# A change to a kernel

A Trainium2 kernel in raw Bass. Each change is traced through the code before it is run; then its result is given, and at the end why.

## The inputs

From the reference program:

~~~python
kernel_name = 'mk_adaln_d1_jaxref_r4_21b4d1'
~~~

The reference program's inputs, by name, type and shape:

~~~text
L0_attn_x: float32 [1, 4096, 512]
L0_attn_w_qkv: float32 [512, 1536]
L0_attn_w_out: float32 [512, 512]
L0_attn_ln_scale: float32 [32]
L0_attn_ln_bias: float32 [32]
L0_ffn_w_gate: float32 [512, 2048]
L0_ffn_w_up: float32 [512, 2048]
L0_ffn_w_down: float32 [2048, 512]
L0_c: float32 [1, 512]
L0_wmod: float32 [512, 3072]
~~~

## The kernel

This version passes the check below. Parts that the changes do not touch are left out, as marked.

~~~python
from contextlib import ExitStack
import numpy as np
import concourse.bass as bass
from concourse import mybir
F32 = mybir.dt.float32
F32R = mybir.dt.float32r
BF16 = mybir.dt.bfloat16
F16 = mybir.dt.float16
I32 = mybir.dt.int32
ALU = mybir.AluOpType
ACT = mybir.ActivationFunctionType
AX = mybir.AxisListType
RMAX = bass.bass_isa.ReduceOp.max
P = 128
N = 4096
E = 512
H = 16
D = E // H
# ... lines 19 to 21 left out
CHUNK = 512
NCH = N // CHUNK
BPC = CHUNK // P
HPG = P // D
NG = H // HPG
EPS = 1e-5
START = 1
ROPE_BASE = 10000.0
def setup_phase(nc, keep, ins):
    with ExitStack() as ctx:
        sb = lambda name, shape, dt=F32: ctx.enter_context(nc.sbuf_tensor(name, shape, dt))
        sem = lambda name: ctx.enter_context(nc.semaphore(name))
# ... lines 34 to 43 left out
        mod_ps = [ctx.enter_context(nc.psum_tensor(f"mod_ps{s}", [P, E], F32)) for s in range(6)]
# ... lines 45 to 83 left out
        def _(pe):
            pe.wait_ge(wide_done, 1)
            for s in range(6):
                pe.wait_ge(wmod_loaded[s], 16)
                for k in range(KT):
                    mm = pe.matmul(mod_ps[s][:, :], silu_wide[:, k, :], wmod[:, k, s * E:(s + 1) * E],
                                   start=(k == 0), stop=(k == KT - 1))
                mm.then_inc(mod_summed, 1)
        @block.vector
        def _(dve):
            dve.memset(keep["eps"][:, :], EPS)
            dve.wait_ge(ident_ready, 1)
            for n, s in enumerate((0, 1, 3, 4)):
# ... lines 97 to 102 left out
            for n, (s, gate) in enumerate(((2, gate_a), (5, gate_b))):
# ... lines 104 to 113 left out
def projection_phase(nc, keep, ins, qk_scr, v_scr):
    with ExitStack() as ctx:
        sb = lambda name, shape, dt=F32: ctx.enter_context(nc.sbuf_tensor(name, shape, dt))
        pb = lambda name, shape: ctx.enter_context(nc.psum_tensor(name, shape, F32))
        sem = lambda name: ctx.enter_context(nc.semaphore(name))
# ... lines 119 to 121 left out
        HALF = D // 2
# ... lines 123 to 185 left out
        def live(t):
            return not isinstance(t, int) or 0 <= t < NB
        def steps(eng, step):
            for s in range(FIRST, PEELED):
                step(s, s % 2)
            with eng.Fori(0, (NB - 2 - PEELED) // 2) as i:
# ... lines 192 to 195 left out
        def wait(eng, s, value):
            if not isinstance(value, int) or value > 0:
                eng.wait_ge(s, value)
# ... lines 199 to 202 left out
        def _(sp):
            def step(s, par):
# ... lines 205 to 208 left out
                if isinstance(s, int) and s == -1:
# ... lines 210 to 229 left out
        def _(pe):
            def step(s, par):
                if live(s + 1):
# ... lines 233 to 235 left out
                    for k in range(KT):
                        mm = pe.transpose(xT_ps[:, k, :], xn[1 - par][:, k * P:(k + 1) * P], ident[:, :])
                    mm.then_inc(xT_ready, 1)
                if live(s - 3):
# ... lines 240 to 242 left out
                    for c in range(QK // P):
                        mm = pe.transpose(qkT_ps[:, c * P:(c + 1) * P], qkn[:, c * HPG:(c + 1) * HPG, :], ident[:, :])
                    mm.then_inc(turned, 1)
                if live(s):
                    wait(pe, hT_ready, s + 1)
                    wait(pe, parts_ready, s - 1)
                    if isinstance(s, int) and s == 0:
                        pe.wait_ge(wqkv_loaded, KT * 16)
                    for c in range(2):
                        for k in range(KT):
                            mm = pe.matmul(qk_ps[par][:, c * H:(c + 1) * H, :], hT[par][:, k, :],
                                           wqkv[:, k, c * E:(c + 1) * E], start=(k == 0), stop=(k == KT - 1))
                    mm.then_inc(qk_summed, 1)
                    wait(pe, v_ready, s)
                    for k in range(KT):
                        mm = pe.matmul(v_ps[:, :], hT[par][:, k, :], wqkv[:, k, 2 * E:3 * E],
                                       start=(k == 0), stop=(k == KT - 1))
                    mm.then_inc(v_summed, 1)
            steps(pe, step)
        @block.vector
        def _(dve):
            def step(s, par):
# ... lines 265 to 300 left out
                if live(s + 2):
                    wait(dve, xn_ready, s + 2)
                    dve.sem_inc(aggregate_open, 1)
# ... lines 304 to 308 left out
                if live(s + 2):
                    t = s + 2
                    wait(dve, xstd_done, t + 1)
                    dve.reciprocal(x_rstd[:, :], x_std[:, :]).then_inc(xrstd_done, 1)
                if live(s - 2):
                    t = s - 2
                    wait(dve, hrstd_ready, t + 1)
                    wait(dve, turned, t)
                    dve.tensor_tensor(qkn[:, :, :], cent[par][:, :, :],
                                      hrstd[:, :].unsqueeze(2).broadcast_to([P, QKH, D]), ALU.mult).then_inc(qkn_ready, 1)
                if live(s + 2):
                    t = s + 2
                    wait(dve, xrstd_done, t + 1)
                    wait(dve, xT_ready, t - 1)
                    dve.tensor_scalar(xn[par][:, :], x_in[par][:, :], x_mv[:, 0:1], x_rstd[:, :],
                                      ALU.subtract, ALU.mult).then_inc(xn_ready, 1)
                if live(s - 1):
                    t = s - 1
                    wait(dve, rot_ready, t + 1)
                    dve.tensor_reduce(hsum[:, :], rot[:, :, :], AX.X, ALU.add).then_inc(hsum_done, 1)
                    wait(dve, hsum_done, t + 1)
                    wait(dve, cent_ready, t)
                    dve.tensor_scalar(hmean[:, :], hsum[:, :], 1.0 / D, None, ALU.mult).then_inc(hmean_ready, 1)
            steps(dve, step)
        @block.scalar
        def _(act):
            def step(s, par):
                odd = 1 - par
                if live(s - 2):
                    t = s - 2
                    wait(act, cent_ready, t + 1)
                    wait(act, hvar_ready, t)
                    act.activation(csq[:, :, :], cent[par][:, :, :], ACT.Square).then_inc(csq_ready, 1)
                if live(s - 3):
                    t = s - 3
                    wait(act, turned, t + 1)
                    wait(act, round_ready, t)
                    wait(act, rest_ready, t)
                    act.activation(qkT[:, :], qkT_ps[:, :], ACT.Identity, bias=keep["qk_bias"][:, :],
                                   scale=keep["qk_scale"][:, :]).then_inc(qkT_ready, 1)
                if live(s - 1):
                    t = s - 1
                    wait(act, v_summed, t + 1)
                    wait(act, v_stored[odd], dmas(t, odd))
                    act.activation(v_out[odd][:, :], v_ps[:, :], ACT.Copy).then_inc(v_ready, 1)
                if live(s - 2):
                    t = s - 2
                    wait(act, hvar_ready, t + 1)
                    act.activation(hstd[:, :], hvar[:, :], ACT.Sqrt, bias=eps[:, :], scale=1.0 / D).then_inc(hstd_ready, 1)
                if live(s + 2):
                    t = s + 2
                    wait(act, xstat_done, t * 2 + 2)
                    act.activation(x_std[:, :], x_mv[:, 1:2], ACT.Sqrt, bias=eps[:, :]).then_inc(xstd_done, 1)
            steps(act, step)
        @block.gpsimd
        def _(pool):
            def step(s, par):
                odd = 1 - par
                if live(s - 1):
                    t = s - 1
                    wait(pool, parts_ready, t + 1)
                    wait(pool, hsum_done, t)
                    wait(pool, cent_ready, t)
                    pool.tensor_tensor(rot[:, :, :], rot_cos[:, :, :], rot_sin[:, :, :], ALU.add).then_inc(rot_ready, 1)
                if live(s - 3):
                    t = s - 3
                    wait(pool, round_ready, t + 1)
                    wait(pool, rest_stored[odd], dmas(t, odd))
                    pool.tensor_tensor(qk_rest[odd][:, :, :].rearrange("p c n -> p (c n)"), qkT[:, :],
                                       qk_round[odd][:, :, :].rearrange("p c n -> p (c n)").bitcast(F32),
                                       ALU.subtract).then_inc(rest_ready, 1)
                if live(s - 1):
                    t = s - 1
                    wait(pool, hmean_ready, t + 1)
                    wait(pool, qkn_ready, t - 1)
                    wait(pool, csq_ready, t - 1)
                    pool.tensor_tensor(cent[odd][:, :, :], rot[:, :, :],
                                       hmean[:, :].unsqueeze(2).broadcast_to([P, QKH, D]), ALU.subtract).then_inc(cent_ready, 1)
            steps(pool, step)
def attention_phase(nc, keep, ins, qk_scr, v_scr, att_scr):
# ... lines 389 to 395 stand in the diff
        HALVES = HPG // PAIR
        PIECES = 4
        PIECE = CHUNK // PIECES
        APART = 3
        k_stack = sb("k_stack", [P, HPG, N], F32R)
        v_grp = sb("v_grp", [P, NB, P])
        q_stack = [sb(f"q_stack{i}", [P, HPG, CHUNK], F32R) for i in range(QBUF)]
        squares = [sb(f"squares{i}", [P, PAIR, CHUNK]) for i in range(SQBUF)]
        powers = [sb(f"powers{i}", [P, PAIR, CHUNK]) for i in range(POWBUF)]
        sums = [sb(f"sums{i}", [P, PAIR, CHUNK]) for i in range(SUMBUF)]
        ones = sb("ones", [P, D])
        inv_den = sb("inv_den", [P, CHUNK])
        att = [sb(f"att{i}", [P, CHUNK]) for i in range(2)]
        weights = sb("weights", [P, KT, E])
        piece_max = sb("piece_max", [P, 3, NG * PIECES])
        own_max = sb("own_max", [P, 6])
        score_ps = [ctx.enter_context(nc.psum_tensor(f"score_ps{i}", [P, PAIR, CHUNK], F32)) for i in range(2)]
        num_ps = [ctx.enter_context(nc.psum_tensor(f"num_ps{i}", [P, CHUNK], F32)) for i in range(2)]
        den_ps = [ctx.enter_context(nc.psum_tensor(f"den_ps{i}", [P, CHUNK], F32)) for i in range(2)]
        k_loaded = [sem(f"k_loaded{c}") for c in range(NCH)]
        q_loaded = [sem(f"q_loaded{i}") for i in range(QBUF)]
        kv_free = sem("kv_free")
        q_free = sem("q_free")
        ones_ready = sem("ones_ready")
        scores_ready = sem("scores_ready")
        squares_ready = sem("squares_ready")
        masked_ready = sem("masked_ready")
        select_open = sem("select_open")
        dma_open = sem("dma_open")
        dve_powers = sem("dve_powers")
        act_powers = sem("act_powers")
        step_used = sem("step_used")
        sums_ready = sem("sums_ready")
        sums_used = sem("sums_used")
        inverse_ready = sem("inverse_ready")
        att_ready = sem("att_ready")
        att_stored = [sem(f"att_stored{i}") for i in range(2)]
        weights_loaded = sem("weights_loaded")
        surveyed = sem("surveyed")
        own_ready = sem("own_ready")
        sizes_ready = sem("sizes_ready")
        steps = [(j, i) for j in range(NCH) for i in range(BPC * (j + 1))]
        S = len(steps)
        U = HALVES * S
        diagonals = [u for u in range(U) if steps[u // HALVES][1] >= BPC * steps[u // HALVES][0]]
        chunk_end = [max(st for st in range(S) if steps[st][0] == j) for j in range(NCH)]
        last_use = {max(st for st in range(S) if steps[st][1] == BPC * c + BPC - 1): c for c in range(NCH)}
        pair_starts = [st for st, (j, i) in enumerate(steps) if i < BPC * j and i % 2 == 0 and i // 2 % 4 != 3]
        adds = [(st, half) for st in pair_starts for half in range(HALVES)]
        summed = {HALVES * (st + second) + half: n for n, (st, half) in enumerate(adds) for second in range(2)}
        by_act = [u for u in range(U) if u not in diagonals and u % 8 == 7]
        by_dve = [u for u in range(U) if u not in by_act]
        AP, DP, A = len(by_act), len(by_dve), len(adds)
        def den_items(s):
            direct = [("powers", s - WEIGH_LAG)] if s >= WEIGH_LAG and HALVES * (s - WEIGH_LAG) not in summed else []
            return direct + [("sum", st) for st in pair_starts if st + 1 + WEIGH_LAG + SUM_LAG == s]
        den_order = [[item for s in range(S + WEIGH_LAG) for item in den_items(s) if steps[item[1]][0] == j] for j in range(NCH)]
        def first_query(u):
            j, i = steps[u // HALVES]
# ... lines 455 to 469 stand in the diff
        att_dst = att_scr.rearrange("(g p) n -> g p n", g=NG)
        quarters = [ins[w].rearrange("(k p) (g n) -> g p k n", p=P, g=NG) for w in ("w_gate", "w_up")]
        quarters.append(ins["w_down"].rearrange("(g k p) n -> g p k n", p=P, g=NG))
        SURVEY_AT = (90, 150, 210)
        Q_PARTS = (0, 0, 1, 1)
        K_PARTS = (0, 1, 0, 1)
        KV_DMAS = len(K_PARTS) + 1
# ... lines 477 to 501 stand in the diff
                j, i = steps[st]
                n0 = first_query(u)
                if i == 0 and half == 0:
# ... lines 505 to 523 stand in the diff
                    for h in range(PAIR):
                        hh = half * PAIR + h
                        mm = pe.matmul(num_ps[j % 2][hh * D:(hh + 1) * D, n0:], v_grp[:, i, hh * D:(hh + 1) * D],
                                       powers[u % POWBUF][:, h, n0:], start=(i == 0), stop=(st == chunk_end[j]))
                        if hh == 0 and st in chunk_end:
                            mm.then_inc(q_free, 1)
                if HALVES * st in summed:
                    mm.then_inc(step_used, 1)
            def denominators(g, item):
                kind, st = item
                j = steps[st][0]
                n0 = first_query(HALVES * st)
                for hh in range(HPG):
                    half, h = hh // PAIR, hh % PAIR
                    if kind == "powers":
                        src = powers[(HALVES * st + half) % POWBUF]
                    else:
                        n = adds.index((st, half))
                        src = sums[n % SUMBUF]
                        if h == 0:
                            pe.wait_ge(sums_ready, g * A + (n + 1))
                    mm = pe.matmul(den_ps[j % 2][hh * D:(hh + 1) * D, n0:], ones[:, :], src[:, h, n0:],
# ... lines 546 to 588 stand in the diff
                                   pattern=[[0, PAIR], [1, P]], channel_multiplier=-1).then_inc(masked_ready, 1)
# ... lines 590 to 647 stand in the diff
                    for j in range(NCH):
# ... lines 649 to 662 stand in the diff
                dve.tensor_reduce(own_max[:, t:t + 1], src, axis=AX.X, op=ALU.max, apply_absolute_value=True).then_inc(own_ready, 1)
def mlp_phase(nc, keep, ins, att_scr, out):
    with ExitStack() as ctx:
        sb = lambda name, shape, dt=F32: ctx.enter_context(nc.sbuf_tensor(name, shape, dt))
        sem = lambda name: ctx.enter_context(nc.semaphore(name))
        ident, cols, eps, sizes = keep["ident"], keep["cols"], keep["eps"], keep["sizes"]
        PL = 4
        IC = INNER // (PL * P)
        KI = INNER // P
        PARTS = 2
        HALF = KT // 2
        FIRST_BANKS = (2, 3)
        LAST_BANKS = (0, 1)
        BANKS = FIRST_BANKS + LAST_BANKS
        PRODUCTS = ((0, 0), (0, 1), (1, 0))
        PPC = IC * PL
        TINY = 2.0 ** -30
        EXPONENT = 0x7F800000
        w_out = sb("w_out", [P, KT, E])
        w_gate = sb("w_gate", [P, PARTS, KT, IC, PL, P], F16)
        w_up = sb("w_up", [P, PARTS, KT, IC, PL, P], F16)
        w_down = sb("w_down", [P, PARTS, KI, E], F16)
        staged = [sb(f"staged{i}", [P, HALF, PL * P]) for i in range(2)]
        feed = sb("feed", [P, NG * CHUNK])
        att = feed[:, :].rearrange("p (g n) -> p g n", g=NG)
        xn = feed[:, :].rearrange("p (b e) -> p b e", b=BPC)
        x_mid = [sb(f"x_mid{i}", [P, BPC, E]) for i in range(2)]
        stats = sb("stats", [P, BPC, 6])
        mv = sb("mv", [P, BPC, 2])
        std = sb("std", [P, BPC])
        rstd = sb("rstd", [P, BPC])
        turned = sb("turned", [P, CHUNK])
        hT = [sb(f"hT_mid{i}", [P, PARTS, KT, CHUNK], F16) for i in range(2)]
        silu = [sb(f"silu{i}", [P, CHUNK]) for i in range(2)]
        hid = [sb(f"hid{i}", [P, PL, CHUNK]) for i in range(2)]
        size = sb("size", [P, PL, CHUNK])
        early = sb("early", [P, 3, CHUNK], BF16)
        late = sb("late", [P, 3, CHUNK], BF16)
        score = sb("score", [P, PL, CHUNK], BF16)
        kept = sb("kept", [P, PARTS, PL, CHUNK], F16)
        bound = sb("bound", [P, 4])
        power = sb("power", [P, 4])
        inverse = sb("inverse", [P, 4])
        scale = sb("scale", [P, 4])
        root = sb("root", [P, 2])
        kept_scale = sb("kept_scale", [P, 1])
        unscale = sb("unscale", [P, 3])
        shift_b = sb("shift_b", [P, KT])
        scale_b = sb("scale_b", [P, KT])
        ring = [ctx.enter_context(nc.psum_tensor(f"ring{i}", [P, E], F32)) for i in range(4)]
        y_ps = [ctx.enter_context(nc.psum_tensor(f"y_ps{i}", [P, E], F32)) for i in range(BPC)]
        w_out_loaded = sem("w_out_loaded")
        w_out_gated = sem("w_out_gated")
        staged_loaded = [sem(f"staged_loaded{i}") for i in range(2)]
        down_gated = sem("down_gated")
        w_high = sem("w_high")
        w_rest = sem("w_rest")
        scale_step = sem("scale_step")
        att_loaded = sem("att_loaded")
        x_loaded = [sem(f"xr_loaded{i}") for i in range(2)]
        projected = sem("projected")
        mid_ready = sem("mid_ready")
        stat_step = sem("stat_step")
        norm_open = sem("norm_open")
        std_ready = sem("std_ready")
        rstd_ready = sem("rstd_ready")
        xn_ready = sem("xnm_ready")
        xT_ready = sem("xTm_ready")
        turned_ready = sem("turned_ready")
        high_ready = sem("high_ready")
        hT_ready = sem("hTm_ready")
        pair_ready = sem("pair_ready")
        silu_ready = sem("silu_ready")
        hid_ready = sem("hid_ready")
        size_ready = sem("size_ready")
        early_ready = sem("early_ready")
        late_ready = sem("late_ready")
        part_ready = sem("part_ready")
        score_ready = sem("score_ready")
        select_ready = sem("select_ready")
# ... lines 743 to 761 left out
        def chunks(eng, chunk):
            chunk(0, 0)
            with eng.Fori(0, (NCH - 2) // 2) as i:
                for b in range(2):
                    chunk(i * 2 + (1 + b), 1 - b)
            chunk(NCH - 1, (NCH - 1) % 2)
        def last(c):
            return isinstance(c, int) and c == NCH - 1
        def wait(eng, s, value):
            if not isinstance(value, int) or value > 0:
                eng.wait_ge(s, value)
# ... lines 773 to 776 left out
        def _(sp):
# ... lines 778 to 784 left out
            def chunk(c, par):
                if not (isinstance(c, int) and c == 0):
# ... lines 787 to 791 left out
            sp.wait_ge(out_ready, NCH * BPC)
            sp.dma_start(out_v[NCH - 1], x_mid[(NCH - 1) % 2][:, :, :]).then_inc(out_stored[(NCH - 1) % 2], 16)
            for par in range(2):
                sp.wait_ge(out_stored[par], NCH // 2 * 16)
        @block.gpsimd
        def _(pool):
            for n, (kind, i, h) in enumerate(STAGES):
# ... lines 799 to 803 left out
        def _(pe):
            def project(c, banks):
                wait(pe, att_loaded, (c + 1) * 16)
                for b in banks:
                    if b == banks[0]:
                        wait(pe, hid_ready, (c - 1) * PPC + (2 * PL + 2 if banks == FIRST_BANKS else 2 * PL + 3))
                    for k in range(NG):
                        mm = pe.matmul(ring[b][:, :], att[:, k, b * P:(b + 1) * P], w_out[:, k, :],
                                       start=(k == 0), stop=(k == NG - 1))
                    mm.then_inc(projected, 1)
            def turn(c, banks):
                wait(pe, xn_ready, c * BPC + BPC)
                for k in banks:
                    if k == banks[0]:
                        wait(pe, hid_ready, (c - 1) * PPC + (3 * PL + 2 if banks == FIRST_BANKS else 3 * PL + 3))
                    for b in range(BPC):
                        mm = pe.transpose(ring[k][:, b * P:(b + 1) * P], xn[:, b, k * P:(k + 1) * P], ident[:, :])
                    mm.then_inc(xT_ready, 1)
            def gate_up(c, par, n):
                i, a = n // PL, n % PL
                if isinstance(c, int) and c == 0 and a == 0:
# ... lines 825 to 834 left out
                for w, bank in ((w_gate, ring[2 * (n % 2)]), (w_up, ring[2 * (n % 2) + 1])):
                    for k in range(KT):
                        for m, (wp, hp) in enumerate(PRODUCTS):
                            mm = pe.matmul(bank[:, :], w[:, wp, k, i, a, :], hT[par][:, hp, k, :],
                                           start=(k == 0 and m == 0), stop=(k == KT - 1 and m == 2))
                mm.then_inc(pair_ready, 1)
            def down(c, i):
                if isinstance(c, int) and c == 0:
# ... lines 843 to 847 left out
                for b in range(BPC):
                    for a in range(PL):
                        for m, (kp, wp) in enumerate(PRODUCTS):
                            mm = pe.matmul(y_ps[b][:, :], kept[:, kp, a, b * P:(b + 1) * P],
                                           w_down[:, wp, i * PL + a, :], start=(i == 0 and a == 0 and m == 0),
                                           stop=(i == IC - 1 and a == PL - 1 and m == 2))
                    if b < BPC - 1:
                        if i == IC - 1:
                            mm.then_inc(y_ready, 1)
                    elif i < IC - 1:
                        mm.then_inc(down_done, 1)
                    else:
                        mm.then_inc(y_ready, 1)
            pe.wait_ge(w_out_gated, 1)
            project(0, BANKS)
            turn(0, BANKS)
            def chunk(c, par):
                for i in range(IC):
# ... lines 866 to 869 left out
                    if i == 3 and not last(c):
                        turn(c + 1, FIRST_BANKS)
                    if i > 0:
                        down(c, i - 1)
                    elif not (isinstance(c, int) and c == 0):
# ... lines 875 to 877 left out
                    if i == 3 and not last(c):
                        turn(c + 1, LAST_BANKS)
                    gate_up(c, par, i * PL + PL - 1)
            chunks(pe, chunk)
            down(NCH - 1, IC - 1)
        @block.scalar
        def _(act):
            def high(n):
                kind, i, h = STAGES[n]
                if kind == "down":
                    act.wait_ge(down_gated, 2 * i + h + 1)
                    at = i * PL + h * HALF
                    act.activation(w_down[:, 0, at:at + HALF, :], staged[n % 2][:, :, :], ACT.Copy).then_inc(w_high, 1)
# ... lines 891 to 921 left out
            def chunk(c, par):
                for i in range(IC):
                    for a in range(PL):
# ... lines 925 to 932 left out
                        elif a == 0 and not (isinstance(c, int) and c == 0):
                            kept_parts(c - 1, IC - 1)
                        if a == PL - 2 and isinstance(c, int) and c == 0:
# ... lines 936 to 940 left out
            kept_parts(NCH - 1, IC - 1)
        @block.vector
        def _(dve):
# ... lines 944 to 970 left out
            def rest(n):
                kind, i, h = STAGES[n]
                dve.wait_ge(staged_loaded[n % 2], (n // 2 + 1) * 16)
                if kind == "down":
# ... lines 975 to 978 left out
                    at = i * PL + h * HALF
                    dve.wait_ge(w_high, n + 1)
                    dve.tensor_tensor(w_down[:, 1, at:at + HALF, :], staged[n % 2][:, :, :],
                                      w_down[:, 0, at:at + HALF, :], ALU.subtract).then_inc(w_rest, 1)
# ... lines 983 to 991 left out
            def norm(c, par):
                wait(dve, x_loaded[par], dmas(c, par) + 16)
                for n, b in enumerate(BANKS):
# ... lines 995 to 999 left out
                dve.sem_inc(norm_open, 1)
# ... lines 1001 to 1008 left out
            def modulate(c, par):
                for n, k in enumerate(BANKS):
# ... lines 1011 to 1047 left out
            def select(c, i):
# ... lines 1049 to 1051 left out
                for a, (test, least) in enumerate(((ALU.is_ge, 2.0), (ALU.is_ge, 1.0), (ALU.is_ge, 0.0), (ALU.is_le, 1.0))):
# ... lines 1053 to 1071 left out
            def chunk(c, par):
                for i in range(IC):
# ... lines 1074 to 1076 left out
                    elif not (isinstance(c, int) and c == 0):
# ... lines 1078 to 1081 left out
                    if isinstance(c, int) and c == 0:
# ... lines 1083 to 1093 left out
            select(NCH - 1, IC - 1)
            add(NCH - 1, (NCH - 1) % 2)
# ... lines 1096 to 1138 left out
~~~

## The check

Each version is built for the chip and then run in the instruction-level simulator with its race detector on. The run must end, and the outputs must be finite and agree with the reference within bounds. A version can fail by a data race, a semaphore race, a deadlock, NaN or inf, wrong values, a read of memory that it has not written, or a refusal by the build. The simulator fills memory that was never written with NaN and refuses most reads of bytes that still belong to an earlier tile. The race detector takes semaphore waits and drains, with what follows from them, as order. Queue order serves between TensorE's matmuls and transposes, except in the row-tile case below; on another engine it does not order a compute instruction's write after an earlier compute instruction's read, whatever the distance. It also counts as data races, when nothing orders them, two engines on one PSUM bank and 32-partition quadrant, reads included; two matmuls from different row tiles of one tiling mode into one bank and quadrant; and two Pool instructions in which different Q7 cores both read or both write the same 16 partitions, the cores being counted from each operand's start partition. A wait on an engine's compute instruction covers its earlier compute instructions. Most reads of SBUF or PSUM bytes last written under another tensor's name are refused, padding included.

## Change 1, to the kernel above

~~~diff
--- before.py
+++ after.py
@@ -389,7 +389,7 @@
     with ExitStack() as ctx:
         sb = lambda name, shape, dt=F32: ctx.enter_context(nc.sbuf_tensor(name, shape, dt))
         sem = lambda name: ctx.enter_context(nc.semaphore(name))
-        QBUF, SQBUF, POWBUF, SUMBUF, LAG = 2, 5, 12, 4, 5
+        QBUF, SQBUF, POWBUF, SUMBUF, LAG = 2, 4, 12, 4, 5
         WEIGH_LAG = 2
         SUM_LAG = 2
         PAIR = 2
@@ -455,15 +455,24 @@
             return max(0, i - BPC * j) * P
         def up_to(members, u):
             return sum(m <= u for m in members)
+        def wait(eng, s, value):
+            if not isinstance(value, int) or value > 0:
+                eng.wait_ge(s, value)
         def wait_powers(eng, g, u):
             if u in by_act:
-                eng.wait_ge(act_powers, g * AP + (up_to(by_act, u) + START))
+                wait(eng, act_powers, g * AP + up_to(by_act, u))
             else:
-                eng.wait_ge(dve_powers, g * DP + (up_to(by_dve, u) + START))
+                wait(eng, dve_powers, g * DP + (up_to(by_dve, u) if u >= 0 else u + 1))
         def wait_powers_free(eng, g, u):
-            eng.wait_ge(step_used, g * S + (max(u - POWBUF + HALVES, 0) // HALVES + START))
+            wait(eng, step_used, g * S + (u - POWBUF + HALVES) // HALVES)
             if u - POWBUF in summed:
-                eng.wait_ge(sums_ready, g * A + (summed[u - POWBUF] + 1))
+                wait(eng, sums_ready, g * A + (summed[u - POWBUF] + 1))
+        def groups(eng, group):
+            group(0)
+            with eng.Fori(1, NG) as g:
+                group(g)
+        def is_first(g):
+            return isinstance(g, int) and g == 0
         k_src = qk_scr[:, E:2 * E, :].rearrange("a (g h d) n -> a g d h n", g=NG, h=HPG)
         q_src = qk_scr[:, 0:E, :].rearrange("a (g h d) n -> a g d h n", g=NG, h=HPG)
         v_src = v_scr.rearrange("(t p) (g e) -> g p t e", p=P, g=NG)
@@ -477,25 +486,23 @@
         block = ctx.enter_context(nc.Block())
         @block.sync
         def _(sp):
-            with sp.Fori(0, NG) as g:
+            def group(g):
                 for c in range(NCH):
-                    sp.wait_ge(kv_free, g * NCH + (c + 1))
+                    sp.wait_ge(ones_ready, 1)
+                    wait(sp, kv_free, g * NCH + (c + 1 - NCH))
                     for a, part in enumerate(K_PARTS):
                         sp.dma_start(k_stack[a * D:(a + 1) * D, :, c * CHUNK:(c + 1) * CHUNK].bitcast(F32),
                                      k_src[part, g, :, :, c * CHUNK:(c + 1) * CHUNK]).then_inc(k_loaded[c], 16)
                     sp.dma_start(v_grp[:, c * BPC:(c + 1) * BPC, :],
                                  v_src[g, :, c * BPC:(c + 1) * BPC, :]).then_inc(k_loaded[c], 16)
                     sp.wait_ge(ones_ready, 1)
-                    sp.wait_ge(q_free, g * NCH + (c + 1))
+                    wait(sp, q_free, g * NCH + (c + 1 - QBUF))
                     for a, part in enumerate(Q_PARTS):
                         sp.dma_start(q_stack[c % QBUF][a * D:(a + 1) * D, :, :].bitcast(F32),
                                      q_src[part, g, :, :, c * CHUNK:(c + 1) * CHUNK]).then_inc(q_loaded[c % QBUF], 16)
+            groups(sp, group)
         @block.tensor
         def _(pe):
-            pe.sem_inc(step_used, START)
-            pe.sem_inc(sums_used, START)
-            pe.sem_inc(kv_free, NCH)
-            pe.sem_inc(q_free, QBUF)
             pe.wait_ge(ones_ready, 1)
             def scores(g, u):
                 st, half = u // HALVES, u % HALVES
@@ -505,19 +512,20 @@
                     pe.wait_ge(q_loaded[j % QBUF], (g * (NCH // QBUF) + (j // QBUF + 1)) * (16 * len(Q_PARTS)))
                 if i == BPC * j and half == 0:
                     pe.wait_ge(k_loaded[j], (g + 1) * (16 * KV_DMAS))
-                pe.wait_ge(squares_ready, g * U + (max(u - 1, 0) + START))
+                wait(pe, squares_ready, g * U + (u - 1))
                 for h in range(PAIR):
                     hh = half * PAIR + h
                     mm = pe.matmul(score_ps[u % 2][:, h, n0:], k_stack[:, hh, i * P:(i + 1) * P],
                                    q_stack[j % QBUF][:, hh, n0:], start=True, stop=True)
-                    if half == 0 and h == 0 and st - WEIGH_LAG - 1 in last_use:
+                    before = st - WEIGH_LAG - 1
+                    if half == 0 and h == 0 and (before in last_use or before + S in last_use and not is_first(g)):
                         mm.then_inc(kv_free, 1)
                 mm.then_inc(scores_ready, 1)
             def numerators(g, st):
                 j, i = steps[st]
                 n0 = first_query(HALVES * st)
                 if i == 0:
-                    pe.wait_ge(att_ready, g * NCH + (max(j - 1, 0) + START))
+                    wait(pe, att_ready, g * NCH + (j - 1))
                 for half in range(HALVES):
                     u = HALVES * st + half
                     wait_powers(pe, g, u)
@@ -546,43 +554,43 @@
                                    start=(item == den_order[j][0]), stop=(item == den_order[j][-1]))
                     if kind == "sum" and h == PAIR - 1:
                         mm.then_inc(sums_used, 1)
-                    if st == S - 1 and hh == 0:
-                        mm.then_inc(kv_free, 1)
                 if kind == "powers":
                     mm.then_inc(step_used, 1)
-            with pe.Fori(0, NG) as g:
-                for s in range(S + WEIGH_LAG):
-                    if s < S:
-                        scores(g, HALVES * s)
-                    if s >= WEIGH_LAG:
-                        numerators(g, s - WEIGH_LAG)
-                    if s < S:
-                        scores(g, HALVES * s + 1)
-                    for item in den_items(s):
-                        denominators(g, item)
+            def group(g):
+                for s in range(S):
+                    of, turn = (g, s) if s >= WEIGH_LAG else (g - 1, s + S)
+                    begun = s >= WEIGH_LAG or not is_first(g)
+                    scores(g, HALVES * s)
+                    if begun:
+                        numerators(of, turn - WEIGH_LAG)
+                    scores(g, HALVES * s + 1)
+                    if begun:
+                        for item in den_items(turn):
+                            denominators(of, item)
+            groups(pe, group)
+            for turn in range(S, S + WEIGH_LAG):
+                numerators(NG - 1, turn - WEIGH_LAG)
+                for item in den_items(turn):
+                    denominators(NG - 1, item)
         @block.scalar
         def _(act):
-            act.sem_inc(squares_ready, START)
-            act.sem_inc(act_powers, START)
-            with act.Fori(0, NG) as g:
+            def group(g):
                 for u in range(U):
                     n0 = first_query(u)
                     act.wait_ge(scores_ready, g * U + (u + 1))
-                    if u >= SQBUF:
-                        wait_powers(act, g, u - SQBUF)
-                    else:
-                        act.wait_ge(dve_powers, g * DP + START)
+                    wait_powers(act, g, u - SQBUF)
                     act.activation(squares[u % SQBUF][:, :, n0:], score_ps[u % 2][:, :, n0:], ACT.Square).then_inc(squares_ready, 1)
                     if u - 1 in by_act:
                         m = u - 1
-                        act.wait_ge(squares_ready, g * U + (m + 1 + START))
+                        act.wait_ge(squares_ready, g * U + (m + 1))
                         wait_powers_free(act, g, m)
                         act.activation(powers[m % POWBUF][:, :, :], squares[m % SQBUF][:, :, :], ACT.Square).then_inc(act_powers, 1)
+            groups(act, group)
         @block.gpsimd
         def _(pool):
             def select(g, u):
                 n0 = first_query(u)
-                pool.wait_ge(squares_ready, g * U + (u + 1 + START))
+                pool.wait_ge(squares_ready, g * U + (u + 1))
                 pool.sem_inc(select_open, 1)
                 corner = squares[u % SQBUF][:, :, n0:n0 + P]
                 pool.affine_select(out=corner, in_=corner, compare_op=ALU.is_ge, fill=0.0, base=0,
@@ -590,58 +598,60 @@
             def add(g, n):
                 st, half = adds[n]
                 u = HALVES * st + half
-                pool.wait_ge(sums_used, g * A + (max(n - SUMBUF + 1, 0) + START))
+                wait(pool, sums_used, g * A + (n - SUMBUF + 1))
                 wait_powers(pool, g, u)
                 wait_powers(pool, g, u + HALVES)
                 pool.tensor_tensor(sums[n % SUMBUF][:, :, :], powers[u % POWBUF][:, :, :],
                                    powers[(u + HALVES) % POWBUF][:, :, :], ALU.add).then_inc(sums_ready, 1)
             def store(g, j):
-                pool.wait_ge(att_ready, g * NCH + (j + 1 + START))
+                pool.wait_ge(att_ready, g * NCH + (j + 1))
                 pool.sem_inc(dma_open, 1)
                 pool.dma_start(att_dst[g, :, j * CHUNK:(j + 1) * CHUNK], att[j % 2][:, :]).then_inc(att_stored[j % 2], 16)
+            def store_before(g, j):
+                if not is_first(g):
+                    store(g - 1, j)
             def load_weights(g, t):
-                pool.wait_ge(surveyed, g * (3 * PIECES) + (t * PIECES + START))
+                wait(pool, surveyed, (g * 3 + t) * PIECES)
                 pool.sem_inc(dma_open, 1)
                 pool.dma_start(weights[:, :, :], quarters[t][g]).then_inc(weights_loaded, 16)
             events = [(u, select, u) for u in diagonals]
             events += [(HALVES * (adds[n][0] + 1) + adds[n][1] + 0.5, add, n) for n in range(A)]
-            events += [(HALVES * chunk_end[j] + LAG + APART * PIECES + 4.5, store, j) for j in range(NCH)]
+            stores = [HALVES * chunk_end[j] + LAG + APART * PIECES + 4.5 for j in range(NCH)]
+            events += [(at, store, j) if at < U else (at - U, store_before, j) for j, at in enumerate(stores)]
             events += [(at - 20.5, load_weights, t) for t, at in enumerate(SURVEY_AT)]
             events.sort(key=lambda event: event[0])
-            with pool.Fori(0, NG) as g:
+            def group(g):
                 for _, stage, n in events:
                     stage(g, n)
+            groups(pool, group)
+            store(NG - 1, NCH - 1)
             pool.wait_ge(own_ready, 6)
             pool.partition_all_reduce(keep["sizes"][:, :], own_max[:, :], channels=P, reduce_op=RMAX).then_inc(sizes_ready, 1)
             for i in range(2):
                 pool.wait_ge(att_stored[i], NG * NCH // 2 * 16)
         @block.vector
         def _(dve):
-            dve.sem_inc(dve_powers, START)
-            dve.sem_inc(att_ready, START)
-            dve.sem_inc(surveyed, START)
             dve.memset(ones[:, :], 1.0).then_inc(ones_ready, 1)
             def normalise(g, j, p):
                 part = slice(p * PIECE, (p + 1) * PIECE)
-                dve.wait_ge(step_used, g * S + (chunk_end[j] + 1 + START))
+                dve.wait_ge(step_used, g * S + (chunk_end[j] + 1))
                 dve.reciprocal(inv_den[:, part], den_ps[j % 2][:, part]).then_inc(inverse_ready, 1)
                 if p == PIECES - 1:
-                    if j >= 2:
-                        dve.wait_ge(att_stored[j % 2], (g * (NCH // 2) + j // 2) * 16)
+                    wait(dve, att_stored[j % 2], (g * (NCH // 2) + j // 2) * 16)
                     dve.wait_ge(inverse_ready, (g * NCH + (j + 1)) * PIECES)
                     dve.tensor_tensor(att[j % 2][:, :], num_ps[j % 2][:, :], inv_den[:, :], ALU.mult).then_inc(att_ready, 1)
             def survey(g, t, p):
                 dve.wait_ge(weights_loaded, (g * 3 + (t + 1)) * 16)
                 dve.tensor_reduce(piece_max[:, t, bass.ts(g * PIECES + p, 1)], weights[:, p, :], axis=AX.X, op=ALU.max,
                                   apply_absolute_value=True).then_inc(surveyed, 1)
-            with dve.Fori(0, NG) as g:
+            def group(g):
                 for u in range(U):
                     n0 = first_query(u)
                     if u in by_dve:
                         if u in diagonals:
                             dve.wait_ge(masked_ready, g * len(diagonals) + (diagonals.index(u) + 1))
                         else:
-                            dve.wait_ge(squares_ready, g * U + (u + 1 + START))
+                            dve.wait_ge(squares_ready, g * U + (u + 1))
                         wait_powers_free(dve, g, u)
                         sq = squares[u % SQBUF][:, :, n0:]
                         dve.tensor_tensor(powers[u % POWBUF][:, :, n0:], sq, sq, ALU.mult).then_inc(dve_powers, 1)
@@ -649,14 +659,15 @@
                         after = u - (HALVES * chunk_end[j] + HALVES + LAG)
                         if after % APART == 0 and 0 <= after // APART < PIECES:
                             normalise(g, j, after // APART)
+                        if (after + U) % APART == 0 and 0 <= (after + U) // APART < PIECES and not is_first(g):
+                            normalise(g - 1, j, (after + U) // APART)
                     for t, at in enumerate(SURVEY_AT):
                         if (u - at) % APART == 0 and 0 <= (u - at) // APART < PIECES:
                             survey(g, t, (u - at) // APART)
-                for p in range(PIECES):
-                    normalise(g, NCH - 1, p)
-                for i in range(2):
-                    dve.wait_ge(att_stored[i], (g + 1) * (NCH // 2 * 16))
-            dve.wait_ge(surveyed, 3 * PIECES * NG + START)
+            groups(dve, group)
+            for p in range(PIECES):
+                normalise(NG - 1, NCH - 1, p)
+            dve.wait_ge(surveyed, 3 * PIECES * NG)
             for t in range(3):
                 dve.tensor_reduce(own_max[:, t:t + 1], piece_max[:, t, :], axis=AX.X, op=ALU.max).then_inc(own_ready, 1)
             for t, src in ((3, keep["cols"][:, 3, :]), (4, keep["cols"][:, 2, :]), (5, keep["gate_b"][:, :])):
~~~

### Trace

1. The diff, hunk by hunk.
 - `SQBUF` goes 5 to 4; this touches `squares` slots.
 - `wait`, `groups` and `is_first` are added. `wait_powers` and `wait_powers_free` drop `START` and may take values reaching back into the previous group.
 - SP: the `kv_free` and `q_free` waits become `c + 1 - NCH` and `c + 1 - QBUF`. Group 0 is peeled.
 - PE: the four preloading `sem_inc` lines go. `scores` waits `g * U + (u - 1)`. The eighth `kv_free` moves to the next group's step 2. `numerators` waits `att_ready` at `g * NCH + (j - 1)`. The last `WEIGH_LAG` turns of a group move into the next group.
 - ACT: slot waits become `wait_powers(act, g, u - SQBUF)`.
 - Pool: `store_before` is added, the other waits are rebased, and one store follows the loop.
 - DVE: chunk 7's `normalise` calls move into the next group's `u` loop. The group-end `att_stored` waits go.

2. Sizes. `HPG` = 4, `PAIR` = 2, `HALVES` = 2, `NG` = 4. `S` = 4·(1+…+8) = 144 and `U` = 288. `chunk_end` is 3, 11, 23, 39, 59, 83, 111, 143. Chunk 0 is steps 0–3 and chunk 1 is steps 4–11.

3. Does a four-slot `squares` ring stay covered across groups? 288 % 4 = 0, so at `u` = 0..3 the previous holders are 284..287. These are all diagonals, hence in `by_dve`. `wait_powers(act, g, -4)` waits for `g * DP - 3`, which is exactly the count after 284. `u` = -1 gives `g * DP`. Within a group, `u` = 11 looks at 7, an ACT power issued at iteration 8. The ring is covered.

4. `powers` has 12 slots and 288 % 12 = 0. At `u` = 0 of a later group the wait is `g * S - 5`, so step 138 has been used by PE. Steps 138 and 139 are a summed pair (`i` = 26, 13 % 4 = 1), yet `u - POWBUF in summed` is false for -12. Can DVE overwrite slot 0 while Pool still adds from it? PE meets `("sum", 138)` at `s` = 143 and waits `sums_ready` for both halves before `scores(g, 0)`. DVE's power 0 waits on the square of that score. The chain Pool, PE, ACT, DVE closes the question.

5. `kv_free`. In group 0 it rises at steps 118, 122, …, 142, which is 7 times. The eighth comes at `st` = 2 of the next group (`before` = -1, `before + S` = 143), after `numerators` of 143 at `s` = 1. SP for group 1 waits 1 for chunk 0 and 8 for chunk 7. The counts agree, and matmuls complete in program order, as the Trainium skill states under TensorE.

6. `q_free`. Group 1 chunk 0 needs 7 (chunk 6 released, slot 0). Chunk 1 needs 8, which comes from `numerators` of step 143 at `s` = 1 of group 1. That turn needs only chunk 0 loaded, so there is no cycle here.

7. `score_ps[u % 2]` needs square `u - 2`, count `g * U + (u - 1)`. At `u` = 0 of group 1 this is 287, which is the count after square 286. Right.

8. `att_ready` against the moved `normalise`: when does chunk 7 of the previous group get finished? In DVE's loop `after = u - (286 + 2 + 5)`, so `after + U` = `u - 5`. The condition `(after + U) % APART == 0` with quotients 0..3 gives `u` = 5, 8, 11, 14. Piece 3, which carries `.then_inc(att_ready, 1)`, comes at `u` = 14. It stands after DVE's own powers for 13 and 14 in program order.

9. Who waits for that count? `numerators(g, 4)` has `j` = 1 and `i` = 0, so `wait(pe, att_ready, g * NCH + (j - 1))` asks for 8 in group 1. Counts 1..7 come from chunks 0..6 of group 0 (chunk 6 ends at `u` = 222 + 16 = 238). The eighth is chunk 7's, from DVE iteration 14 of group 1.

10. Where does PE stand then? `numerators(g, 4)` is reached at `s` = 6. The order at that turn is `scores(g, HALVES * s)` = `scores(g, 12)`, then `numerators(g, 4)`, then `scores(g, 13)`. So scores 0..12 of group 1 are issued and 13 is behind the wait.

11. Can DVE reach iteration 14's `normalise` with scores only up to 12? At `u` = 13, 13 % 8 = 5 puts it in `by_dve`. Step 6 is `j` = 1, `i` = 2, not a diagonal, so DVE executes `dve.wait_ge(squares_ready, g * U + (u + 1))` with value 302. ACT's square 13 waits `scores_ready` at 302, which comes only from `scores(1, 13)`. PE holds at `att_ready` 8, and DVE has given 7. Nothing else increments `att_ready`, now that the START increment is gone along with START in the waits. The cycle PE → DVE → ACT → PE is closed.

12. Why do chunks inside a group escape this? Chunk 0's last piece falls at `u` = 6 + 16 = 22. Chunk 2's first numerator is step 12 at `s` = 14, where scores reach 28, beyond 22. At the group seam, chunk 0 has only 4 steps between chunk 7 and chunk 1, so scores reach 12 against a needed 14. The former version ran chunk 7's four pieces at group end, outside the `u` loop, so the seam did not exist. Group 0 does not hang either, since its value 0 is skipped.

13. Remaining places. `store_before` takes only chunk 7, at 309.5 - 288 = 21.5; chunk 6's store is at 245.5. DVE's wait on `att_stored[1]` for group 1 chunk 1 would come at `u` = 38, later than that store. `load_weights` waits `(g * 3 + t) * PIECES`, the total of earlier surveys. `sums_used` at `n - 3` reaches back correctly for four slots. No earlier race appears in these lines: group 0 waits are the old ones less `START`, with nonpositive ones skipped.

14. Weighing. The only fault found is the cycle in group 1, and it does not depend on timing: each of the three queues holds a wait that only the next one can release. Group 0 should run cleanly, after which the kernel is expected to stop at group 1, turn 6, with `att_ready` at 7 against 8. The forecast is a deadlock.

Verdict before the run: it deadlocks (chance of passing: 3 in 100).

### Result

The version deadlocked.

~~~text
DeadlockException: Deadlock detected!
simulate(): machine quiescent with 6 timeline(s) still parked — deadlock:
  Core 0: ACT waits for PE, PE waits for DVE, DVE waits for ACT.
  The program has branches, so an instruction said to be still to come may never run.
  Core 0: ACT is stuck at I-8756 (RegisterAlu, just before kernel.py:582): scores_ready (Sem163) is 301 and must be >= 302. PE I-4067 (Matmult, kernel.py:518) adds 1 on each pass of its loop, and PE is stuck in that loop at I-4224; 287 more instructions would add to it.
  Core 0: PE is stuck at I-4224 (RegisterAlu, just before kernel.py:534): att_ready (Sem174) is 7 and must be >= 8. DVE I-13941 (TensorTensor, kernel.py:642) would add 1, but comes 10 instructions after I-13912, where DVE is stuck; 8 more instructions would add to it.
  Core 0: DVE is stuck at I-13912 (EventSemaphore, just before kernel.py:657): squares_ready (Sem164) is 301 and must be >= 302. ACT I-8669 (Activation, kernel.py:582) adds 1 on each pass of its loop, and ACT is stuck in that loop at I-8756; 287 more instructions would add to it.
  Core 0: PL is stuck at I-11539 (TensorTensor, kernel.py:604): dve_powers (Sem168) is 273 and must be >= 275. DVE I-13824 (TensorTensor, kernel.py:657) adds 1 on each pass of its loop, and DVE is stuck in that loop at I-13912; 259 more instructions would add to it.
  Core 0: SP is stuck at I-20891 (FusedRegOps, just before kernel.py:501): q_free (Sem161) is 9 and must be >= 10. PE I-4097 (Matmult, kernel.py:534) adds 1 on each pass of its loop, and PE is stuck in that loop at I-4224; 8 more instructions would add to it.
~~~

## Trying a fix

Step 11 found this fault: PE's `att_ready` 7 against 8, ACT's `scores_ready` 301 against 302 and DVE's `squares_ready` 301 against 302 are its three waits. The repair must finish chunk 7 by iteration 12, and before chunk 0's `inv_den` pieces begin at 13.

~~~diff
--- before.py
+++ after.py
@@ -660,6 +660,7 @@
                         if after % APART == 0 and 0 <= after // APART < PIECES:
                             normalise(g, j, after // APART)
-                        if (after + U) % APART == 0 and 0 <= (after + U) // APART < PIECES and not is_first(g):
-                            normalise(g - 1, j, (after + U) // APART)
+                        if after + U == 0 and not is_first(g):
+                            for p in range(PIECES):
+                                normalise(g - 1, j, p)
                     for t, at in enumerate(SURVEY_AT):
                         if (u - at) % APART == 0 and 0 <= (u - at) // APART < PIECES:
~~~

All four pieces run at `u` = 5, needing only PE's turn 1, so `att_ready` 8 precedes PE's turn 6. They also finish before chunk 0 overwrites `inv_den` at 13; that iteration's wait for square 13 covers power 9, hence the earlier multiply. `inverse_ready` totals become sequential. The remaining risk is a seam race or a later count that the hang hid; the rebased waits recount correctly, so a pass is likely. Chance of passing: 88 in 100.

The patched version passed the check.

The pass confirms that finishing chunk 7 at `u` = 5 cures the cycle; no later fault appeared, though the patched version was not run on a chip. It gives up the `APART` spacing of these pieces and keeps their move into the next group. The forecast's "needing only PE's turn 1" is false: before `normalise`, DVE does power 5, and `scores(g, 5)` comes in turn 2. No run tested the `inv_den` clash alone. No further place needs mending.

## Why change 1 failed

The rule comes from the code: each in-order queue stops at a wait until the semaphore reaches the value, and in this cycle only another queue raises it. Before the change, chunk 7's four pieces ran at group end, outside the `u` loop, so no power of the next group stood before the last of them.

The waits are plain semaphore waits with no dependence on timing, so a chip would hang too (not run). The Trainium skill's hang guide lists an unsatisfiable set of semaphore waits as a usual cause.

The trace in hindsight. The forecast was right, and for the real cause: steps 8 to 11 decided it.

Step 3 is false in "`u` = 11 looks at 7, an ACT power issued at iteration 8". Power 7 is step 3 of chunk 0, a diagonal, so it is in `by_dve`. The first ACT power is 15, issued at iteration 16 and looked at by `u` = 19. The ring stays covered.

Step 13 is false in "at 309.5 - 288 = 21.5; chunk 6's store is at 245.5". The sum is 286 + 5 + 12 + 4.5 = 307.5, giving 19.5, and chunk 6's store is at 243.5. The order against `u` = 38 still holds. Its phrase "group 0 waits are the old ones less `START`" is too wide: with `SQBUF` = 4, ACT's slot wait looks back 4 squares where it looked back 5, which is what the smaller ring needs, and SP's `kv_free` and `q_free` waits are lower by `NCH` and `QBUF`, to match the preloads that went.

The trace also misses a clash that the hang hid. Chunk 0's first piece would overwrite its part of `inv_den` at `u` = 13, before chunk 7's multiply reads it at `u` = 14. This is read from the code; the failing version stopped before it. The patched version ends chunk 7 at `u` = 5, which removes this clash too.

The failing run shows that the queues get through their group 0 pass in the simulator; chunk 7 of group 0 is never completed there, since its fourth `normalise` piece is the one that is missing.

To carry over. When end-of-group work is moved into the next group's loop, compute the iteration at which its final increment now comes, and compare it with the last item the waiting engine issues before its wait. Do this at the seam, where the first chunk is shortest, and check there too that a shared buffer is read before the next chunk overwrites it.
